# A change to a kernel

A Trainium2 kernel in raw Bass. Each change is traced through the code before it is run; then its result is given, and at the end why.

## The inputs

From the reference program:

~~~python
kernel_name = 'mk_early_fusion_d1_tok_img768_r4_316690'
~~~

The reference program's inputs, by name, type and shape:

~~~text
x: float32 [16, 3, 112, 112]
txt: float32 [16, 128, 192]
L0_tok_pl_w: float32 [192, 3, 16, 16]
L0_tok_pl_b: float32 [192]
L0_tok_pl_dw: float32 [192, 1, 3, 3]
L0_tok_pl_pw: float32 [192, 192, 1, 1]
L0_tok_pl_pwb: float32 [192]
L0_tok_pg_w1: float32 [192, 768, 1, 1]
L0_tok_pg_b1: float32 [192]
L0_tok_pg_dw: float32 [192, 1, 3, 3]
L0_tok_pg_pw: float32 [192, 192, 1, 1]
L0_tok_pg_pwb: float32 [192]
L0_tok_pg_w2: float32 [192, 192, 1, 1]
L0_tok_pg_b2: float32 [192]
L0_tok_alpha: float32 [1, 192, 1, 1]
L0_tok_f1_dw: float32 [192, 1, 3, 3]
L0_tok_f1_pw: float32 [192, 192, 1, 1]
L0_tok_f1_pwb: float32 [192]
L0_tok_f2_dw: float32 [192, 1, 3, 3]
L0_tok_f2_pw: float32 [192, 192, 1, 1]
L0_tok_f2_pwb: float32 [192]
L0_tok_f3_dw: float32 [192, 1, 3, 3]
L0_tok_f3_pw: float32 [192, 192, 1, 1]
L0_tok_f3_pwb: float32 [192]
L0_tok_ln_g: float32 [192]
L0_tok_ln_b: float32 [192]
L0_tok_cls: float32 [1, 1, 192]
L0_attn_w_qkv: float32 [192, 576]
L0_attn_b_qkv: float32 [576]
L0_attn_scale: float32 [12]
L0_attn_w_proj: float32 [192, 192]
L0_attn_b_proj: float32 [192]
L0_ffn_frac: float32 [2, 256]
L0_ffn_Wq: float32 [192, 192]
L0_ffn_bq: float32 [192]
L0_ffn_Wk: float32 [192, 192]
L0_ffn_bk: float32 [192]
L0_ffn_Wv: float32 [192, 192]
L0_ffn_bv: float32 [192]
L0_ffn_Wo: float32 [192, 192]
L0_ffn_bo: float32 [192]
L0_ffn_gamma: float32 []
L0_ffn_ln1_g: float32 [192]
L0_ffn_ln1_b: float32 [192]
L0_ffn_ln2_g: float32 [192]
L0_ffn_ln2_b: float32 [192]
L0_ffn_Wg: float32 [4, 192]
L0_ffn_bg: float32 [4]
L0_ffn_W1: float32 [4, 192, 768]
L0_ffn_b1: float32 [4, 768]
L0_ffn_W2: float32 [4, 768, 192]
L0_ffn_b2: float32 [4, 192]
~~~

## The kernel

This version passes the check below. Parts that the changes do not touch are left out, as marked.

~~~python
from contextlib import ExitStack
import numpy as np
import concourse.bass as bass
from concourse import mybir
F32 = mybir.dt.float32
BF16 = mybir.dt.bfloat16
F32R = mybir.dt.float32r
I32 = mybir.dt.int32
ALU = mybir.AluOpType
ACT = mybir.ActivationFunctionType
AX = mybir.AxisListType
B, D, HEADS, HD = 16, 192, 12, 16
HC = D // 2
HH = HEADS // 2
# ... lines 15 to 17 left out
NTXT = 128
NB = NI + 1
T = NTXT + NB
T2 = 2 * T
TP = NTXT + 64
# ... lines 23 to 35 left out
TERMS = 6
SROWS = TERMS * HD
XW = 3 * 128
XN = 2 * NTXT + 64 + NB
# ... lines 40 to 53 left out
CHAIN_STEPS = {"dve_tok": 15, "dve_front0": 19, "dve_front1": 10, "dve_norm1": 13, "dve_split": 8, "dve_max0": 8, "dve_max1": 8,
               "dve_out0": 1, "dve_out1": 1, "dve_x2": 27, "dve_moe": 16, "act_deviation": 2}
FILL = {
    "start": 4, "norm": 1, "query": 4, "key": 3, "value": 0, "kc": 2, "g": 2, "u": 1, "ss": 2,
# ... lines 58 to 60 left out
    "next query": 2,
}
FILL_A7 = {
    "start": 4, "norm": 4, "query": 4, "key": 0, "value": 0, "kc": 1, "g": 2, "u": 1, "ss": 2,
# ... lines 65 to 67 left out
    "next query": 2,
}
FILL_B7 = {
    "start": 0, "norm": 0, "query": 3, "key": 2, "value": 0, "kc": 0, "g": 0, "u": 0, "ss": 17,
# ... lines 72 to 74 left out
    "next query": 0,
}
WARM = {
    "norm": 4, "query": 9, "key": 6, "value": 0, "kc": 4, "g": 3, "u": 5, "ss": 4,
# ... lines 79 to 81 left out
    "next query": 9, "start": 0,
# ... lines 83 to 92 left out
def build(nc, a):
    ctx = ExitStack()
    with ctx:
# ... lines 96 to 113 left out
        masks = sb("masks", [128, T2], BF16)
# ... lines 115 to 132 left out
        kst = [sb(f"kst{s}", [128, HEADS, 2 * TP], BF16) for s in range(2)]
        va = [sb(f"va{s}", [128, 4, HEADS, VW]) for s in range(2)]
        PS = ctx.enter_context(nc.psum_tensor("PS", [128, 8, 512], F32))
        scr_q = [nc.dram_tensor(f"scr_q{s}", (2, 3, HD, HH * 2 * TP), BF16).ap() for s in range(2)]
        scr_k = [nc.dram_tensor(f"scr_k{s}", (2, 3, HD, HH * 2 * TP), BF16).ap() for s in range(2)]
# ... lines 138 to 141 left out
        with ExitStack() as tk:
# ... lines 143 to 146 left out
            masks_f = tsb("masks_f", [128, T2])
# ... lines 148 to 185 left out
            with nc.Block() as block:
# ... lines 187 to 271 left out
                def _(dve):
                    ch = Chain(dve, tdve, 0, 0)
                    for s in range(2):
                        nc.vector.memset(kst[s][SROWS:128, :, :], 1.0)
# ... lines 276 to 419 left out
        q32 = [sb(f"q32{s}", [HC, 2, 2, TP]) for s in range(2)]
        k32 = sb("k32", [HC, 2, 2, TP])
        rem = sb("rem", [HC, 2, 2, TP])
        qs = sb("qs", [HC, 2, 3, 2 * TP], BF16)
        ks = sb("ks", [HC, 2, 3, 2 * TP], BF16)
        qst = [sb(f"qst{s}", [128, HEADS, 2 * TP], BF16) for s in range(2)]
        mx = sb("mx", [128, 3, HEADS])
# ... lines 427 to 429 left out
        mrows = sb("mrows", [3 * HEADS, 2 * TP], BF16)
        probs = sb("probs", [128, PROB_UNITS, 3, T2])
# ... lines 432 to 446 left out
        flat_qst = qst[1][:].rearrange("p h j -> p (h j)").bitcast(F32)
        W1_PARTS = ((0, 0, 1536, flat_probs[:, 0:1536]), (0, 1536, 3072, flat_probs[:, 1536:3072]),
                    (1, 0, 2304, flat_qst[:, 0:2304]), (1, 2304, 3072, flat_probs[:, 3072:3840]))
        both = ("xn_ready xT_psum xT_ready q_psum q_f32 k_psum k_f32 v_psum v_ready q_split k_split "
                "q_stored k_stored q_stacked k_stacked s_psum s_used m_split mT_psum m_rows m_stacked e_psum e_done "
                "pv_psum o_ready oT_psum on_ready oc_psum oc_ready pr_psum pr_read res_ready").split()
        S = {(n, s): sem(f"{n}{s}") for n in both for s in range(2)}
# ... lines 454 to 460 left out
        def at(n, per, k):
            return n * per + k
        def chain(eng, name, r):
            return Chain(eng, S[name], CHAIN_STEPS[name], r)
        def text(t):
            return t[:, :, 0:2 * NTXT].rearrange("p h (b j) -> p h b j", b=2)
        def images(t, n=NB):
            return t[:, :, 2 * NTXT:XW].rearrange("p h (b j) -> p h b j", b=2)[:, :, :, 0:n]
# ... lines 469 to 539 left out
                elif not odd:
                    act.wait_ge(S["ct_psum"], at(m, 1, 1))
                    nc.scalar.copy(combT[:, 0:XN], PS[0:E, 4, 0:XN]).then_inc(S["ct_ready"], 1)
        class MoeDve(Moe):
            def expert(self, e):
                dve, m = self.eng, self.m
                if e == 0:
                    dve.wait_ge(S["comb_ready"], at(m, 1, 1))
                dve.wait_ge(S["h_used"], at(m, UNITS, FT * (e + 1)))
                for i in range(3):
                    ins = nc.vector.scalar_tensor_tensor(out=acc[:, i, :], in0=tile_psum((6, 7), i),
                                                         scalar=comb[:, i, e:e + 1], in1=(acc if e else x2)[:, i, :],
                                                         op0=ALU.mult, op1=ALU.add)
                ins.then_inc(S["y_used"], 1)
                dve.wait_ge(S["y_used"], at(m, E + 1, e + 1))
            def bias(self):
                dve, m = self.eng, self.m
                dve.wait_ge(S["bias_psum"], at(m, 1, 1))
                nc.vector.tensor_tensor(acc[:, 0:2, :], PS[:, 6, 0:2 * D].rearrange("p (i d) -> p i d", i=2), acc[:, 0:2, :],
                                        ALU.add)
                nc.vector.tensor_tensor(acc[:, 2, :], PS[:, 7, 0:D], acc[:, 2, :], ALU.add).then_inc(S["y_used"], 1)
                dve.wait_ge(S["y_used"], at(m, E + 1, E + 1))
            def step(self, u, odd):
                if u == UNITS and odd:
                    self.bias()
                elif u and u % FT == 0 and (odd or u == UNITS):
                    self.expert(u // FT - 1)
            def finish(self):
                dve, m = self.eng, self.m
                ch = chain(dve, "dve_moe", m)
                dve_moments(dve, ch, 1, acc)
                dve.wait_ge(S["stored"], at(m, 80, 1))
                ch.link(dve_scaled(1, acc, fin))
                ch.link(nc.vector.tensor_tensor(fin[:], fin[:], row(R_L2G, 3), ALU.mult))
                ch.link(nc.vector.tensor_tensor(fin[:], fin[:], row(R_L2B, 3), ALU.add))
                dve.wait_ge(S["fin_h1"], at(m, 1, 1))
                nc.vector.tensor_tensor(fin[:], fin[:], h1_fin[:], ALU.add).then_inc(S["fin_ready"], 1)
                ch.end()
        class NoMoe:
            def rest(self):
                pass
            def point(self, name, u=None):
                pass
            def finish(self):
                pass
        def pe_warm(n):
            for _ in range(n):
                nc.tensor.matmul(PS[:, 7, 0:T2], ident_bf[:], masks[:], start=True, stop=True)
        class WarmPe(NoMoe):
            def point(self, name, u=None):
                pe_warm(WARM[name] if u is None else WARM[name][u])
        def moe_of(cls, eng, m, fill):
            return NoMoe() if m is None else cls(eng, m, fill)
        def pe_turn_in(pe, s, r):
            pe.wait_ge(S["xn_ready", s], at(r, 1, 1))
            for h in range(2):
                for i in range(3):
                    ins = nc.tensor.transpose(PS[0:HC, front(s, r)[h], 128 * i:128 * i + 128], xn[s][:, i, HC * h:HC * h + HC],
                                              ident[:])
            ins.then_inc(S["xT_psum", s], 1)
        def pe_project(pe, banks, w, x, done):
            for m in range(2):
                for k in range(2):
                    ins = nc.tensor.matmul(PS[0:HC, banks[m], 0:XN], w_at[:, w, k, HC * m:HC * m + HC], x[:, k, 0:XN],
                                           start=(k == 0), stop=(k == 1))
            ins.then_inc(done, 1)
        def pe_tokens(banks, w, x, done):
            for i in range(3):
                for k in range(2):
                    ins = nc.tensor.matmul(tile_psum(banks, i), tile_cols(x, k, i), w_at[:, w, k, :],
                                           start=(k == 0), stop=(k == 1))
            ins.then_inc(done, 1)
        def pe_query(pe, s, r):
            pe.wait_ge(S["xT_ready", s], at(r, 1, 1))
            pe_project(pe, front(s, r), 4 * s, xT[s], S["q_psum", s])
        def pe_key(pe, s, r):
            if s:
                pe.wait_ge(S["xc_ready"], at(r, 1, 1))
            pe.wait_ge(S["q_f32", s], at(r, 1, 1))
            pe_project(pe, front(s, r), 4 * s + 1, xc if s else xT[0], S["k_psum", s])
# ... lines 620 to 654 stand in the diff
            plain_wait(pe)
            for i in range(3):
                src = mpart[:, i, :, :].rearrange("p c h -> p (c h)")
                ins = nc.tensor.transpose(PS[0:3 * HEADS, 3, 128 * i:128 * i + 128], src, ident[:])
            ins.then_inc(S["mT_psum", s], 1)
        def pe_exp_pass(pe, s, r, moe):
            pe.wait_ge(S["s_used", s], at(r, 3 * HH, 3 * HH))
            pe.wait_ge(S["m_stacked", s], at(r, 48, 48))
            for u in range(HH):
                pe_logits(pe, s, r, u, SROWS + 3, kst[s], qst[s], S["e_done", s], S["e_psum", s])
                moe.point(("exp", s), u)
                if u % 2 == 0 and u:
                    pe_values(pe, s, r, u // 2 - 1)
            pe_values(pe, s, r, HH // 2 - 1)
        def pe_values(pe, s, r, g):
            pe.wait_ge(S["e_done", s], at(r, 3 * HH, 6 * g + 6))
            if g:
                pe.wait_ge(S["o_ready", s], at(r, 3, g))
            for b in range(2):
                for i in range(2):
                    for q in range(4):
                        h = 4 * g + q
                        slot = h // 2 % PROB_UNITS
                        pr = probs[:, slot, h % 2, T * b:T * b + T] if i == 0 else \
                            probs[:, slot, 2, T * (h % 2):T * (h % 2) + T]
                        ins = nc.tensor.matmul(PS[32 * q:32 * q + VW, 3, T * b:T * b + T], va[s][:, 2 * i + b, h, :],
                                               pr, start=(i == 0), stop=(i == 1), skip_group_check=True)
            ins.then_inc(S["pv_psum", s], 1)
        def pe_out(pe, s, r, moe):
            pe.wait_ge(S["o_ready", s], at(r, 3, 3))
            for i in range(3):
                for g in range(3):
                    ins = nc.tensor.transpose(PS[:, i, 128 * g:128 * g + 128], osb[:, g, 128 * i:128 * i + 128], ident[:])
            ins.then_inc(S["oT_psum", s], 1)
            moe.point(("turn", s))
            pe.wait_ge(S["on_ready", s], at(r, 1, 1))
            for h in range(2):
                for i in range(3):
                    ins = nc.tensor.transpose(PS[0:HC, h, 128 * i:128 * i + 128], on[:, i, HC * h:HC * h + HC], ident[:])
            ins.then_inc(S["oc_psum", s], 1)
# ... lines 695 to 707 stand in the diff
            for h in range(2):
                for i in range(2):
                    for c in range(2):
                        half = slice(HC * h, HC * h + HC)
# ... lines 712 to 717 stand in the diff
                for c in range(2):
# ... lines 719 to 724 stand in the diff
                ins = nc.tensor.matmul(PS[0:HC, (2, 3)[h], 0:T2], same_head[:], rem[:, h, :, 0:T], start=True, stop=True)
            ins.then_inc(S["ss_psum"], 1)
        def pe_round(pe, a, b, nxt, m, fill):
            moe = WarmPe() if m is None else moe_of(MoePe, pe, m, fill)
            if m is not None:
                pe.wait_ge(S["w_split"], 1)
            moe.point("start")
# ... lines 732 to 754 stand in the diff
                pe_exp_pass(pe, 0, a, moe)
                moe.point(("out", 0))
                pe.wait_ge(S["e_done", 0], at(a, 3 * HH, 3 * HH))
            if b is not None:
                pe_max_pass(pe, 1, b, moe)
                moe.point(("split", 1))
                if a is not None:
                    pe.wait_ge(S["o_ready", 0], at(a, 3, 3))
                pe_max_rows(pe, 1, b)
                pe.wait_ge(S["m_rows", 1], at(b, 1, 1))
            if a is not None:
                pe_out(pe, 0, a, moe)
            moe.point(("rows", 1))
            if a is not None:
                pe.wait_ge(S["pr_read", 0], at(a, 1, 1))
            if b is not None:
                pe_exp_pass(pe, 1, b, moe)
                moe.point(("out", 1))
                pe.wait_ge(S["e_done", 1], at(b, 3 * HH, 3 * HH))
                pe_out(pe, 1, b, moe)
            if nxt is not None:
                pe_turn_in(pe, 0, nxt)
                moe.point("next turn")
                moe.point("next norm")
                pe_query(pe, 0, nxt)
                moe.point("next query")
                pe_key(pe, 0, nxt)
            moe.rest()
            if b is not None:
                pe.wait_ge(S["x2_ready"], at(b, 1, 1))
                for h in range(2):
                    for i in range(3):
                        ins = nc.tensor.transpose(PS[:, (2, 3)[h], 128 * i:128 * i + 128],
                                                  x2_wide[:, i, 128 * h:128 * h + 128], ident[:])
                ins.then_inc(S["x2T_psum"], 1)
            if nxt is not None:
                pe_value(pe, 0, nxt)
            if b is not None:
                pe.wait_ge(S["w_split"], 1)
                pe.wait_ge(S["x2T_lo"], at(b, 1, 1))
                for i in range(3):
                    o = 2 * E * i
                    for k, (x, plane) in enumerate(((x2T_hi, 0), (x2T_lo, 0), (x2T_hi, 1), (x2T_lo, 1))):
                        w = gate_b[:] if plane else gate_a[:].rearrange("p c e -> p (c e)")
                        ins = nc.tensor.matmul(PS[:, 2, o:o + (E if plane else 2 * E)], tile_cols(x, plane, i), w,
                                               start=(k == 0), stop=(k == 3), skip_group_check=True)
                ins.then_inc(S["gate_psum"], 1)
        def pe_first(pe):
            pe_warm(44)
            pe_turn_in(pe, 0, 0)
            pe_warm(4)
            pe_query(pe, 0, 0)
            pe_warm(9)
            pe_key(pe, 0, 0)
            pe_warm(7)
            pe_value(pe, 0, 0)
            pe_warm(56)
            pe_turn_in(pe, 0, 1)
            pe_warm(4)
            pe_query(pe, 0, 1)
            pe_warm(10)
            warm = WarmPe()
            pe.wait_ge(S["v_ready", 0], 1)
            pe_max_pass(pe, 0, 0, warm)
            pe_warm(15)
            pe_max_rows(pe, 0, 0)
            pe_key(pe, 0, 1)
            pe_warm(8)
            pe_exp_pass(pe, 0, 0, warm)
            pe.wait_ge(S["e_done", 0], 3 * HH)
            pe_warm(3)
            pe_out(pe, 0, 0, warm)
            pe_warm(4)
            pe.wait_ge(S["pr_read", 0], 1)
            pe_value(pe, 0, 1)
            pe_warm(14)
        def by_token(bank, half=slice(0, HC)):
            return (PS[half, bank, 0:2 * NTXT].rearrange("p (b j) -> p b j", b=2),
                    PS[half, bank, 2 * NTXT:XW].rearrange("p (b j) -> p b j", b=2)[:, :, 0:NB])
        def act_turn_in(act, s, r):
            act.wait_ge(S["xT_psum", s], at(r, 1, 1))
            first = front(s, r)[0]
            src = PS[0:HC, first:first + 2, 0:XW]
            nc.scalar.copy(xT[s][:], src).then_inc(S["xT_ready", s], 1)
        def act_query(act, s, r):
            act.wait_ge(S["q_psum", s], at(r, 1, 1))
            for h in range(2):
                for src, c in zip(by_token(front(s, r)[h]), (slice(0, NTXT), slice(NTXT, T))):
# ... lines 843 to 849 left out
        def act_key(act, s, r, before):
# ... lines 851 to 853 left out
            for h in range(2):
                for src, c in zip(by_token(front(s, r)[h]), (slice(0, NTXT), slice(NTXT, T))):
# ... lines 856 to 860 left out
        def act_max_rows(act, s, r):
            act.wait_ge(S["mT_psum", s], at(r, 1, 1))
            v = mrows[:].rearrange("p (b j) -> p b j", b=2)
            nc.scalar.copy(v[:, :, 0:NTXT], PS[0:3 * HEADS, 3, 0:256].rearrange("p (b j) -> p b j", b=2))
            nc.scalar.copy(v[:, :, NTXT:TP], PS[0:3 * HEADS, 3, 256:384].rearrange("p (b j) -> p b j", b=2))\
                .then_inc(S["m_rows", s], 1)
        def act_exp_pass(act, s, r, moe):
            for u in range(HH):
                if u == PROB_UNITS:
                    act.wait_ge(S["pv_psum", s], at(r, 3, 1))
                for bank in range(3):
                    act.wait_ge(S["e_psum", s], at(r, 3 * HH, 3 * u + bank + 1))
                    nc.scalar.activation(probs[:, u % PROB_UNITS, bank, :], PS[:, bank, 0:T2], ACT.Exp)\
# ... lines 874 to 877 left out
            act_values(act, s, r, HH // 2 - 1)
        def act_values(act, s, r, g):
            act.wait_ge(S["pv_psum", s], at(r, 3, g + 1))
            o = PS[:, 3, 0:T2].rearrange("p (b j) -> p b j", b=2)
            nc.scalar.copy(osb[:, g, 0:2 * NTXT].rearrange("p (b j) -> p b j", b=2), o[:, :, 0:NTXT])
            nc.scalar.copy(osb[:, g, 2 * NTXT:XW].rearrange("p (b j) -> p b j", b=2)[:, :, 0:NB], o[:, :, NTXT:T])\
# ... lines 884 to 889 left out
        def act_deviation(act, b, moe):
# ... lines 891 to 898 left out
            z = rem[:, :, :, 0:T]
            nc.scalar.activation(z, PS[0:HC, 2:4, 0:T2].rearrange("p h (b j) -> p h b j", b=2), ACT.Ln, bias=1e-18,
                                 scale=1.0 / (T - 1)).then_inc(S["ss_read"], 1)
# ... lines 902 to 906 left out
        def act_round(act, a, b, nxt, m, fill):
            moe = moe_of(MoeAct, act, m, fill)
            moe.point("start")
            if b is not None:
# ... lines 911 to 913 left out
                moe.point("query")
# ... lines 915 to 919 left out
            if a is not None:
                for u in range(HH):
# ... lines 922 to 927 left out
            if b is not None:
                for u in range(HH):
# ... lines 930 to 940 left out
            if nxt is not None:
# ... lines 942 to 945 left out
                moe.point("next query")
# ... lines 947 to 969 left out
            for i in range(3):
                ins = nc.vector.bn_stats(stat[:, n, i, :], x[:, i, :])
            ch.link(ins)
            plain_wait(dve)
            for i in range(3):
                ins = nc.vector.bn_aggr(mv[:, n, i, :], stat[:, n, i, :])
            ch.link(ins)
            ch.link(nc.vector.tensor_scalar(lsc[n][:, 0, :], mv[:, n, :, 1], EPS, None, ALU.add))
            root(ch, lsc[n][:])
        def dve_scaled(n, x, y):
            for i in range(3):
                ins = nc.vector.tensor_scalar(y[:, i, :], x[:, i, :], mv[:, n, i, 0:1], lsc[n][:, 2, i:i + 1],
                                              ALU.subtract, ALU.mult)
            return ins
        def dve_split(ch, x, parts, done):
            v = [parts[:, :, c].rearrange("p h (b j) -> p h b j", b=2)[:, :, :, 0:T] for c in range(3)]
            ch.link(nc.vector.tensor_copy(v[0], x[:, :, :, 0:T]))
            ch.link(nc.vector.tensor_tensor(rem[:, :, :, 0:T], x[:, :, :, 0:T], v[0], ALU.subtract))
            ch.link(nc.vector.tensor_copy(v[1], rem[:, :, :, 0:T]))
            nc.vector.tensor_tensor(v[2], rem[:, :, :, 0:T], v[1], ALU.subtract).then_inc(done, 1)
        def dve_value(dve, s, r):
            dve.wait_ge(S["v_psum", s], at(r, 1, 1))
            bv = R_FBV if s else R_BV
            bias = rows[:, bv:bv + 1, :].rearrange("p i (h d) -> p i h d", d=HD)
            nc.vector.tensor_tensor(va[s][:, 0:2, :, 0:HD], PS[:, front(s, r)[0], 0:2 * D].rearrange("p (i h d) -> p i h d", i=2, d=HD),
                                    bias.to_broadcast([128, 2, HEADS, HD]), ALU.add)
            for b in range(2):
                t = slice(64 * b, 64 * b + NB)
                ins = nc.vector.tensor_tensor(va[s][t, 2 + b, :, 0:HD],
                                              PS[t, front(s, r)[1], 0:D].rearrange("p (h d) -> p h d", d=HD),
                                              rows[t, bv, :].rearrange("p (h d) -> p h d", d=HD), ALU.add)
            ins.then_inc(S["v_ready", s], 1)
        def dve_front0(dve, r):
            ch = chain(dve, "dve_front0", r)
            if isinstance(r, int) and r == 1:
                dve.wait_ge(S["txt_early"], 64)
            else:
                dve.wait_ge(S["txt_in"], 64 if isinstance(r, int) and r == 0 else at(r, 64, 0))
            dve.wait_ge(S["img_in"], at(r, 2, 2))
            dve_moments(dve, ch, 0, h_in(r))
            dve_scaled(0, h_in(r), xn[0]).then_inc(S["xn_ready", 0], 1)
            def splits(before):
                dve.wait_ge(S["q_f32", 0], at(r, 1, 1))
                if before is not None:
                    dve.wait_ge(S["q_stored", 1], at(before, 16, 16))
                dve_split(ch, q32[0], qs, S["q_split", 0])
                dve.wait_ge(S["q_split", 0], at(r, 1, 1))
                dve.wait_ge(S["k_f32", 0], at(r, 1, 1))
                if before is not None:
                    dve.wait_ge(S["k_stored", 1], at(before, 16, 16))
                dve_split(ch, k32, ks, S["k_split", 0])
                ch.end()
            return splits
        def tok_norm(dve, lo, hi):
            ch = chain(dve, "dve_tok", 1 if lo else 0)
            for q in range(lo, hi):
                ins = nc.vector.bn_stats(tstat[:, q, :], img_tok[:, q, :])
            ch.link(ins)
            for q in range(lo, hi):
                ins = nc.vector.bn_aggr(tmv[:, q, :], tstat[:, q, :])
            ch.link(ins)
            sc = tsc[:, :, lo:hi]
            ch.link(nc.vector.tensor_scalar(sc[:, 0, :], tmv[:, lo:hi, 1], EPS, None, ALU.add))
            root(ch, sc)
            for q in range(lo, hi):
                ins = nc.vector.tensor_scalar(img_tok[:, q, :], img_tok[:, q, :], tmv[:, q, 0:1], tsc[:, 2, q:q + 1],
                                              ALU.subtract, ALU.mult)
            ch.link(ins)
            x = img_tok[:, lo:hi, :]
            if not lo:
                dve.wait_ge(S["ld_gain"], 16)
            ch.link(nc.vector.tensor_tensor(x, x, tok_gain[:, 0:1, :].to_broadcast([128, hi - lo, D]), ALU.mult))
            nc.vector.tensor_tensor(x, x, tok_gain[:, 1:2, :].to_broadcast([128, hi - lo, D]), ALU.add)\
                .then_inc(S["tok_ready"], 1)
            ch.end()
        def dve_norm1(dve, r):
            ch = chain(dve, "dve_norm1", r)
            dve.wait_ge(S["res_ready", 0], at(r, 1, 1))
            dve_moments(dve, ch, 2, h1)
            ch.end()
# ... lines 1050 to 1056 stand in the diff
            ch.link(nc.vector.tensor_reduce(xbar[:, 1], images(xT[1]), AX.X, ALU.add))
            ch.link(nc.vector.tensor_tensor(xbar[:, 0], xbar[:, 0], xbar[:, 1], ALU.add))
            ch.link(nc.vector.tensor_scalar(xbar[:, 0], xbar[:, 0], 1.0 / T, None, ALU.mult))
            mean = xbar[:, 0].unsqueeze(3)
            nc.vector.tensor_tensor(text(xc), text(xT[1]), mean.to_broadcast([HC, 2, 2, NTXT]), ALU.subtract)
# ... lines 1062 to 1067 stand in the diff
            if a is not None:
                dve.wait_ge(S["k_stored", 0], at(a, 16, 16))
            dve_split(ch, k32, ks, S["k_split", 1])
            moe.point("key")
# ... lines 1072 to 1087 stand in the diff
                ch.link(nc.vector.scalar_tensor_tensor(out=q32[1][:, :, :, 0:T], in0=q32[1][:, :, :, 0:T],
                                                       scalar=chan[:, C_GAMMA:C_GAMMA + 1], in1=rem[:, :, :, 0:T],
                                                       op0=ALU.mult, op1=ALU.mult))
                if a is not None:
                    dve.wait_ge(S["q_stored", 0], at(a, 16, 16))
# ... lines 1093 to 1106 stand in the diff
            for c in range(3):
                ch.link(nc.vector.tensor_copy(mbf[:], mneg[:]))
                ins = nc.vector.tensor_copy(mpart[:, :, c, :], mbf[:])
                if c < 2:
                    ch.link(ins)
                    ch.link(nc.vector.tensor_tensor(mneg[:], mneg[:], mbf[:], ALU.subtract))
            ins.then_inc(S["m_split", s], 1)
            ch.end()
        def dve_out(dve, s, r, moe):
            ch = chain(dve, f"dve_out{s}", r)
            dve.wait_ge(S["oT_psum", s], at(r, 1, 1))
            o = PS[:, 0:3, 0:384].rearrange("p i (h c) -> p i h c", c=32)
            ch.link(nc.vector.reciprocal(rs[:].unsqueeze(3), o[:, :, :, HD:HD + 1]))
            nc.vector.tensor_tensor(on[:].rearrange("p i (h d) -> p i h d", d=HD), o[:, :, :, 0:HD],
                                    rs[:].unsqueeze(3).to_broadcast([128, 3, HEADS, HD]), ALU.mult)\
                .then_inc(S["on_ready", s], 1)
            moe.point(("turn", s))
            moe.point(("back", s))
            dve.wait_ge(S["pr_psum", s], at(r, 1, 1))
            out, res, bo = (x2, xn[1], R_BO) if s else (h1, h_in(r), R_BP)
            if s == 0 and not (isinstance(r, int) and r == 0):
                dve.wait_ge(S["h1_kept"], at(r, 1, 0))
            for i, (lo, hi) in enumerate(((0, 2), (2, 3))):
                src = PS[:, (2, 3)[i], 0:(hi - lo) * D].rearrange("p (i d) -> p i d", d=D)
                ins = nc.vector.tensor_tensor(out[:, lo:hi, :], src, row(bo, hi - lo), ALU.add)
            ins.then_inc(S["pr_read", s], 1)
            dve.wait_ge(S["pr_read", s], at(r, 1, 1))
            nc.vector.tensor_tensor(out[:], out[:], res[:], ALU.add).then_inc(S["res_ready", s], 1)
            ch.end()
        def dve_gate(dve, b, ch):
            dve.wait_ge(S["gate_psum"], at(b, 1, 1))
            parts = PS[:, 2, 0:6 * E].rearrange("p (i c e) -> p i c e", c=2, e=E)
            ch.link(nc.vector.tensor_tensor(gl[:], parts[:, :, 0], bg[:].unsqueeze(1).to_broadcast([128, 3, E]), ALU.add))
            nc.vector.tensor_tensor(gl[:], parts[:, :, 1], gl[:], ALU.add).then_inc(S["gate_used"], 1)
            dve.wait_ge(S["gate_used"], at(b, 1, 1))
            ch.link(nc.vector.tensor_reduce(gs[:, :, 0], gl[:], AX.X, ALU.max))
            nc.vector.tensor_tensor(gl[:], gl[:], gs[:, :, 0:1].to_broadcast([128, 3, E]), ALU.subtract)\
                .then_inc(S["gl_ready"], 1)
            dve.wait_ge(S["ge_ready"], at(b, 1, 1))
            ch.link(nc.vector.tensor_reduce(gs[:, :, 0], gl[:], AX.X, ALU.add))
            ch.link(nc.vector.reciprocal(gs[:, :, 1], gs[:, :, 0]))
            ch.link(nc.vector.tensor_tensor(gl[:], gl[:], gs[:, :, 1:2].to_broadcast([128, 3, E]), ALU.mult))
            mine, other = gl[:].unsqueeze(3).to_broadcast([128, 3, E, E]), gl[:].unsqueeze(2).to_broadcast([128, 3, E, E])
            ch.link(nc.vector.tensor_tensor(cmp1[:], other, mine, ALU.is_gt))
            ch.link(nc.vector.tensor_tensor(cmp2[:], other, mine, ALU.is_equal))
            ch.link(nc.vector.tensor_tensor(cmp2[:], cmp2[:],
                                            lower[:].rearrange("p (i e) -> p i e", e=E).unsqueeze(1).to_broadcast([128, 3, E, E]),
                                            ALU.mult))
            ch.link(nc.vector.tensor_tensor(cmp1[:], cmp1[:], cmp2[:], ALU.add))
            ch.link(nc.vector.tensor_reduce(comb[:], cmp1[:], AX.X, ALU.add))
            ch.link(nc.vector.tensor_scalar(comb[:], comb[:], 1.5, None, ALU.is_lt))
            nc.vector.tensor_tensor(comb[:], comb[:], gl[:], ALU.mult).then_inc(S["comb_ready"], 1)
            ch.end()
        def dve_round(dve, a, b, nxt, m, fill):
            moe = moe_of(MoeDve, dve, m, fill)
# ... lines 1162 to 1175 stand in the diff
            if a is not None:
                moe.point(("rows", 0))
                for u in range(HH):
                    moe.point(("exp", 0), u)
                moe.point(("out", 0))
            if b is not None:
                dve_max_pass(dve, 1, b, moe)
                moe.point(("split", 1))
            if a is not None:
                dve_out(dve, 0, a, moe)
                norm1 = dve_norm1(dve, a)
            moe.point(("rows", 1))
            if b is not None:
                for u in range(HH):
                    moe.point(("exp", 1), u)
                moe.point(("out", 1))
            if nxt is not None:
                splits = dve_front0(dve, nxt)
            if b is not None:
                dve_out(dve, 1, b, moe)
                if nxt is not None:
                    moe.point("next turn")
                ch = chain(dve, "dve_x2", b)
                dve.wait_ge(S["res_ready", 1], at(b, 1, 1))
                dve_moments(dve, ch, 0, x2)
                ch.link(dve_scaled(0, x2, x2))
                ch.link(nc.vector.tensor_tensor(x2, x2, row(R_L1G, 3), ALU.mult))
                ch.link(nc.vector.tensor_tensor(x2_wide[:, :, D:D + DB], x2[:, :, 128:D], row(R_L1B, 3)[:, :, 128:D], ALU.add))
                nc.vector.tensor_tensor(x2, x2, row(R_L1B, 3), ALU.add).then_inc(S["x2_ready"], 1)
            if nxt is not None:
                moe.point("next norm")
            if a is not None:
                norm1()
            if nxt is not None:
                moe.point("next query")
                splits(b)
            moe.rest()
            if b is not None:
                dve.wait_ge(S["x2T_ready"], at(b, 1, 1))
                nc.vector.tensor_tensor(x2T_lo[:], PS[:, 2:4, 0:XW], x2T_hi[:], ALU.subtract).then_inc(S["x2T_lo"], 1)
            if nxt is not None:
                dve_value(dve, 0, nxt)
            if b is not None:
                dve_gate(dve, b, ch)
            if b is None and a is None:
                moe.finish()
        def dve_first(dve):
            none = NoMoe()
            tok_norm(dve, 0, 1)
            splits = dve_front0(dve, 0)
            tok_norm(dve, 1, PAIRS)
            splits(None)
            dve_value(dve, 0, 0)
            splits = dve_front0(dve, 1)
            dve_weights(dve)
            dve_max_pass(dve, 0, 0, none)
            dve.wait_ge(S["q_stored", 0], 16)
            dve.wait_ge(S["k_stored", 0], 16)
            splits(None)
            dve_out(dve, 0, 0, none)
            dve_norm1(dve, 0)()
            dve_value(dve, 0, 1)
        def image(pool, r):
            for b in range(2):
                t = slice(64 * b, 64 * b + NI)
                nc.gpsimd.tensor_copy(h_in(r)[t, 2, :], img_tok[t, r, :]).then_inc(S["img_in"], 1)
                pool.wait_ge(S["img_in"], at(r, 2, b + 1))
                plain_wait(pool)
        def act_weights(act):
            act.wait_ge(S["raw_in"], 16 * len(W1_PARTS))
            for rest, lo, hi, raw in W1_PARTS:
                nc.scalar.copy((w1_rest if rest else w1_hi)[:, lo:hi], raw).then_inc(S["w_cast"], 1)
        def dve_weights(dve):
            ch = chain(dve, "dve_split", 0)
            ch.link(nc.vector.tensor_copy(gate_a[:, 0, :], gate_w[:, 0, :]))
            ch.link(nc.vector.tensor_copy(gate_b[:], gate_w[:, 1, :]))
            ch.link(nc.vector.tensor_tensor(gate_a[:, 1, :], gate_w[:, 0, :], gate_a[:, 0, :], ALU.subtract))
            ch.link(nc.vector.tensor_tensor(gate_b[DB:128], gate_w[DB:128, 1, :], gate_b[DB:128], ALU.subtract))
            for n, (rest, lo, hi, raw) in enumerate(W1_PARTS):
                dve.wait_ge(S["w_cast"], n + 1)
# ... lines 1256 to 1283 left out
        def stack_store(sp, s, r, which):
# ... lines 1285 to 1288 left out
            sp.dma_start(scr.rearrange("h c d (g j) -> (d g) h c j", g=HH), x[:]).then_inc(S[f"{which}_stored", s], 16)
        def stack_load(sp, s, r, which):
            scr, st = (scr_q[s], qst[s]) if which == "q" else (scr_k[s], kst[s])
# ... lines 1292 to 1298 left out
        def stack_max(sp, s, r):
            sp.wait_ge(S["m_rows", s], at(r, 1, 1))
            for c in range(3):
                sp.dma_start(qst[s][SROWS + c:SROWS + c + 1, :, :], mrows[HEADS * c:HEADS * c + HEADS, :])\
                    .then_inc(S["m_stacked", s], 16)
        def store_pair(sp, m):
            sp.wait_ge(S["fin_ready"], at(m, 1, 1))
            out = a["out"][m]
            sp.dma_start(out[:, NB:T, :].rearrange("b t d -> t b d"), fin[:, 0:2, :]).then_inc(S["stored"], 16)
# ... lines 1308 to 1342 left out
        with nc.Block() as block:
# ... lines 1344 to 1368 left out
            def _(dve):
                nc.vector.memset(PS[:, 3, :], 0.0)
                for x in (qs, ks):
                    v = x[:].rearrange("p h c (b j) -> p (h c b) j", b=2)[:, :, T:TP]
# ... lines 1373 to 1378 left out
            def _(pool):
# ... lines 1380 to 1382 left out
                nc.gpsimd.memset(osb[:, :, 2 * NTXT:XW], 1.0)
# ... lines 1384 to 1402 left out
def _layout(i):
    f = {k: np.asarray(v) for k, v in i.items()}
    def halves(v):
        return np.reshape(v, (2, HC)).T
    def chunk(m, r=HC):
        return np.reshape(m, (-1, r, m.shape[-1])).transpose(1, 0, 2)
    turn = np.arange(D).reshape(2, HH, HD).transpose(0, 2, 1).reshape(-1)
    o = {}
    o["x_cols"] = chunk(f["x"].reshape(B, CIN, G7, PATCH, G7, PATCH).transpose(1, 3, 5, 0, 2, 4).reshape(-1, NPOS), 128)
    o["pl_cols"] = chunk(f["L0_tok_pl_w"].reshape(D, -1).T, 128)
# ... lines 1413 to 1429 left out
    pws = [f[f"L0_tok_{n}_pw"].reshape(D, D).T for n in ("pl", "pg", "f1", "f2", "f3")] + [f["L0_tok_pg_w2"].reshape(D, D).T]
    o["w_pw"] = np.stack([chunk(w) for w in pws], 1)
    wqkv = f["L0_attn_w_qkv"]
    ws = [wqkv[:, 0:D][:, turn], wqkv[:, D:2 * D][:, turn], wqkv[:, 2 * D:], f["L0_attn_w_proj"],
          f["L0_ffn_Wq"].T[:, turn], f["L0_ffn_Wk"].T[:, turn], f["L0_ffn_Wv"].T, f["L0_ffn_Wo"].T]
# ... lines 1435 to 1441 left out
    masks = np.zeros((128, T2), np.float32)
    for j in range(128):
        masks[j, [j, NTXT + j]] = BIG
    for b in range(2):
        for j in range(NI):
            masks[64 * b + j, [2 * NTXT + j, 2 * NTXT + NB + j]] = BIG
    o["masks"] = masks
    head = np.arange(HC) % HH
# ... lines 1450 to 1453 left out
    gate = f["L0_ffn_Wg"].T
    o["gate_w"] = np.stack([gate[:128], np.concatenate([gate[128:], gate[128:]])], 1)
    o["b1"] = f["L0_ffn_b1"].reshape(UNITS, 128).T
# ... lines 1457 to 1461 left out
    o["txt"] = f["txt"].reshape(PAIRS, 2, NTXT, D)
    return {k: np.ascontiguousarray(v) for k, v in o.items()}
def kernel(**inputs):
# ... lines 1465 to 1469 left out
    aps["out"] = nc.dram_tensor("out", (PAIRS, 2, T, D), F32, kind="ExternalOutput").ap()
    build(nc, aps)
    r = _run(nc, [{f"in_{k}": v for k, v in arrays.items()}], core_ids=[0])
    return r.results[0]["out"].reshape(B, T, D)
~~~

## The check

Each version is built for the chip and then run in the instruction-level simulator with its race detector on. The run must end, and the outputs must be finite and agree with the reference within bounds. A version can fail by a data race, a semaphore race, a deadlock, NaN or inf, wrong values, a read of memory that it has not written, or a refusal by the build. The simulator fills memory that was never written with NaN and refuses most reads of bytes that still belong to an earlier tile. The race detector takes semaphore waits and drains, with what follows from them, as order. Queue order serves between TensorE's matmuls and transposes, except in the row-tile case below; on another engine it does not order a compute instruction's write after an earlier compute instruction's read, whatever the distance. It also counts as data races, when nothing orders them, two engines on one PSUM bank and 32-partition quadrant, reads included; two matmuls from different row tiles of one tiling mode into one bank and quadrant; and two Pool instructions in which different Q7 cores both read or both write the same 16 partitions, the cores being counted from each operand's start partition. A wait on an engine's compute instruction covers its earlier compute instructions. Most reads of SBUF or PSUM bytes last written under another tensor's name are refused, padding included.

## Change 1, to the kernel above

~~~diff
--- before.py
+++ after.py
@@ -620,35 +620,39 @@
         def pe_value(pe, s, r):
             pe.wait_ge(S["k_f32", s], at(r, 1, 1))
             pe_tokens(front(s, r), 4 * s + 2, xT[s], S["v_psum", s])
-        def pe_logits(pe, s, r, u, rows_, still, move, read, filled):
+        def pe_logits(pe, s, r, u, rows_, still, move, read, filled, first=0):
             for bank in range(3):
                 if u:
                     pe.wait_ge(read, at(r, 3 * HH, 3 * u - 2 + bank))
                 if bank < 2:
                     h = 2 * u + bank
                     for b in range(2):
-                        ins = nc.tensor.matmul(PS[:, bank, T * b:T * b + T], still[0:rows_, h, TP * b:TP * b + NTXT],
+                        ins = nc.tensor.matmul(PS[:, first + bank, T * b:T * b + T], still[0:rows_, h, TP * b:TP * b + NTXT],
                                                move[0:rows_, h, TP * b:TP * b + T], start=(b == 0), stop=(s == 1),
                                                skip_group_check=True)
                 else:
                     for g in range(2):
                         for b in range(2):
-                            ins = nc.tensor.matmul(PS[64 * b:64 * b + 64, 2, T * g:T * g + T],
+                            ins = nc.tensor.matmul(PS[64 * b:64 * b + 64, first + 2, T * g:T * g + T],
                                                    still[0:rows_, 2 * u + g, TP * b + NTXT:TP * b + TP],
                                                    move[0:rows_, 2 * u + g, TP * b:TP * b + T], start=(g == 0),
                                                    stop=(s == 1),
                                                    skip_group_check=True)
                 if s == 0:
-                    own = PS[:, bank, 0:T2].rearrange("p (b j) -> p b j", b=2)
+                    own = PS[:, first + bank, 0:T2].rearrange("p (b j) -> p b j", b=2)
                     own, m = (own[:, :, 0:NTXT], masks[:, 0:2 * NTXT]) if bank < 2 else (own[:, :, NTXT:T], masks[:, 2 * NTXT:T2])
                     ins = nc.tensor.matmul(own, ident_bf[:], m.rearrange("p (b j) -> p b j", b=2), start=False, stop=True,
                                            skip_group_check=True)
                 ins.then_inc(filled, 1)
-        def pe_max_pass(pe, s, r, moe):
+        def pe_stacked(pe, s, r):
             pe.wait_ge(S["q_stacked", s], at(r, 16 * len(Q_RUNS), 16 * len(Q_RUNS)))
             pe.wait_ge(S["k_stacked", s], at(r, 16 * len(K_RUNS), 16 * len(K_RUNS)))
+        def pe_max_unit(pe, s, r, u, first=0):
+            pe_logits(pe, s, r, u, SROWS, qst[s], kst[s], S["s_used", s], S["s_psum", s], first)
+        def pe_max_pass(pe, s, r, moe):
+            pe_stacked(pe, s, r)
             for u in range(HH):
-                pe_logits(pe, s, r, u, SROWS, qst[s], kst[s], S["s_used", s], S["s_psum", s])
+                pe_max_unit(pe, s, r, u)
                 moe.point(("max", s), u)
         def pe_max_rows(pe, s, r):
             pe.wait_ge(S["m_split", s], at(r, 1, 1))
@@ -695,13 +699,14 @@
             moe.point(("back", s))
             pe.wait_ge(S["oc_ready", s], at(r, 1, 1))
             pe_tokens((2, 3), 4 * s + 3, oT, S["pr_psum", s])
-        def pe_deviation(pe, b, moe):
+        def pe_deviation(pe, b, moe, unit):
             for h in range(2):
                 for b_ in range(2):
                     o = D * b_ + HC * h
                     nc.tensor.transpose(PS[:, 0, o:o + HC], k32[:, h, b_, 0:NTXT], ident[0:HC, 0:HC])
                     ins = nc.tensor.transpose(PS[0:NB, 1, o:o + HC], k32[:, h, b_, NTXT:T], ident[0:HC, 0:HC])
             ins.then_inc(S["kc_psum"], 1)
+            unit(3)
             moe.point("kc")
             pe.wait_ge(S["kc_ready"], at(b, 1, 1))
             pe.wait_ge(S["v_ready", 1], at(b, 1, 1))
@@ -712,6 +717,7 @@
                         x = kct[0:NB, 2 + c, half] if i else kct[:, c, half]
                         ins = nc.tensor.matmul(PS[0:HC, 2 + c, half], x, x, start=(i == 0), stop=(i == 1))
             ins.then_inc(S["g_psum"], 1)
+            unit(4)
             moe.point("g")
             pe.wait_ge(S["g_ready"], at(b, 1, 1))
             for h in range(2):
@@ -719,6 +725,7 @@
                     ins = nc.tensor.matmul(PS[0:HC, h, T * c:T * c + T], gsb[:, 2 * c + h, :], q32[1][:, h, c, 0:T],
                                            start=True, stop=True)
             ins.then_inc(S["u_psum"], 1)
+            unit(5)
             moe.point("u")
             pe.wait_ge(S["prod_ready"], at(b, 1, 1))
             for h in range(2):
@@ -732,23 +739,34 @@
             if b is not None:
                 if m is not None:
                     pe.wait_ge(S["gate_used"], at(b, 1, 0))
+                beside = m is None
+                def unit(u):
+                    if beside:
+                        pe_max_unit(pe, 0, a, u, 4)
                 pe_turn_in(pe, 1, b)
+                if beside:
+                    pe_stacked(pe, 0, a)
+                    pe.wait_ge(S["v_ready", 0], at(a, 1, 1))
+                unit(0)
                 moe.point("norm")
                 pe_query(pe, 1, b)
+                unit(1)
                 moe.point("query")
                 pe_key(pe, 1, b)
+                unit(2)
                 moe.point("key")
                 pe_value(pe, 1, b)
                 moe.point("value")
                 if a is not None:
                     pe.wait_ge(S["v_ready", 0], at(a, 1, 1))
-                pe_deviation(pe, b, moe)
+                pe_deviation(pe, b, moe, unit)
                 moe.point("ss")
                 pe.wait_ge(S["ss_read"], at(b, 1, 1))
             if a is not None:
                 if b is None:
                     pe.wait_ge(S["v_ready", 0], at(a, 1, 1))
-                pe_max_pass(pe, 0, a, moe)
+                if m is not None:
+                    pe_max_pass(pe, 0, a, moe)
                 moe.point(("split", 0))
                 pe_max_rows(pe, 0, a)
                 moe.point(("rows", 0))
@@ -1050,7 +1068,7 @@
             def scaled():
                 dve_scaled(2, h1, xn[1]).then_inc(S["xn_ready", 1], 1)
             return scaled
-        def dve_front1(dve, r, a, moe, last):
+        def dve_front1(dve, r, a, moe, last, units):
             ch = chain(dve, "dve_front1", r)
             dve.wait_ge(S["xT_ready", 1], at(r, 1, 1))
             nc.vector.tensor_reduce(xbar[:, 0], text(xT[1]), AX.X, ALU.add)
@@ -1062,6 +1080,8 @@
             nc.vector.tensor_tensor(images(xc, 64), images(xT[1], 64), mean.to_broadcast([HC, 2, 2, 64]),
                                     ALU.subtract).then_inc(S["xc_ready"], 1)
             last.finish()
+            for u in units[0:3]:
+                dve_max_unit(dve, 0, a, u, 4)
             moe.point("norm")
             moe.point("query")
             dve.wait_ge(S["k_f32", 1], at(r, 1, 1))
@@ -1072,16 +1092,22 @@
             dve_value(dve, 1, r)
             moe.point("value")
             moe.point("kc")
+            for u in units[3:4]:
+                dve_max_unit(dve, 0, a, u, 4)
             dve.wait_ge(S["g_psum"], at(r, 1, 1))
             for c in range(2):
                 ins = nc.vector.tensor_tensor(gsb[:, 2 * c:2 * c + 2, :], PS[0:HC, 2 + c, 0:D].rearrange("p (h c) -> p h c", h=2),
                                               same_head[:].unsqueeze(1).to_broadcast([HC, 2, HC]), ALU.mult)
             ins.then_inc(S["g_ready"], 1)
+            for u in units[4:5]:
+                dve_max_unit(dve, 0, a, u, 4)
             moe.point("g")
             dve.wait_ge(S["u_psum"], at(r, 1, 1))
             dve.wait_ge(S["k_split", 1], at(r, 1, 1))
             nc.vector.tensor_tensor(rem[:, :, :, 0:T], PS[0:HC, 0:2, 0:T2].rearrange("p h (b j) -> p h b j", b=2),
                                     q32[1][:, :, :, 0:T], ALU.mult).then_inc(S["prod_ready"], 1)
+            for u in units[5:6]:
+                dve_max_unit(dve, 0, a, u, 4)
             moe.point("u")
             def query(a):
                 dve.wait_ge(S["qf_ready"], at(r, 1, 1))
@@ -1093,14 +1119,18 @@
                 dve_split(ch, q32[1], qs, S["q_split", 1])
                 ch.end()
             return query
+        def dve_max_unit(dve, s, r, u, first=0):
+            for g in range(3):
+                dve.wait_ge(S["s_psum", s], at(r, 3 * HH, 3 * u + g + 1))
+                out = mx[:, 0:2, 2 * u + g] if g < 2 else mx[:, 2, 2 * u:2 * u + 2]
+                nc.vector.tensor_reduce(out, PS[:, first + g, 0:T2].rearrange("p (b j) -> p b j", b=2), AX.X, ALU.max)\
+                    .then_inc(S["s_used", s], 1)
         def dve_max_pass(dve, s, r, moe):
             for u in range(HH):
-                for g in range(3):
-                    dve.wait_ge(S["s_psum", s], at(r, 3 * HH, 3 * u + g + 1))
-                    out = mx[:, 0:2, 2 * u + g] if g < 2 else mx[:, 2, 2 * u:2 * u + 2]
-                    nc.vector.tensor_reduce(out, PS[:, g, 0:T2].rearrange("p (b j) -> p b j", b=2), AX.X, ALU.max)\
-                        .then_inc(S["s_used", s], 1)
+                dve_max_unit(dve, s, r, u)
                 moe.point(("max", s), u)
+            dve_max_split(dve, s, r)
+        def dve_max_split(dve, s, r):
             ch = chain(dve, f"dve_max{s}", r)
             dve.wait_ge(S["s_used", s], at(r, 3 * HH, 3 * HH))
             ch.link(nc.vector.tensor_scalar(mneg[:], mx[:], -1.0, None, ALU.mult))
@@ -1162,14 +1192,17 @@
             last = moe_of(MoeDve, dve, None if m is None or isinstance(m, int) and m == 0 else m - 1, fill)
             moe.point("start")
             if b is not None:
-                query = dve_front1(dve, b, a, moe, last)
+                query = dve_front1(dve, b, a, moe, last, tuple(range(HH)) if m is None else ())
                 if a is None:
                     query(a)
                 moe.point("ss")
             else:
                 last.finish()
             if a is not None:
-                dve_max_pass(dve, 0, a, moe)
+                if m is None:
+                    dve_max_split(dve, 0, a)
+                else:
+                    dve_max_pass(dve, 0, a, moe)
                 moe.point(("split", 0))
             if b is not None and a is not None:
                 query(a)
~~~

### Trace

1. The hunks in order.
- `pe_logits` gains `first=0`. Output banks become `first+0`, `first+1`, `first+2`; operands and waits stay as they were.
- `pe_max_pass` splits into `pe_stacked` (waits on `q_stacked`, `k_stacked`) and `pe_max_unit`.
- `pe_deviation` gains `unit`, called with 3, 4 and 5 after the `kc_psum`, `g_psum` and `u_psum` increments.
- `pe_round` sets `beside = m is None`. Units 0, 1 and 2 follow turn-in, query and key, in banks 4 to 6. The later `pe_max_pass` is skipped when m is None.
- `dve_front1` gains `units`: three after `xc_ready`, then one after the value, one after `g_ready`, one after `prod_ready`.
- `dve_max_pass` splits into `dve_max_unit` (reads `first+g`, writes `mx`, increments `s_used`) and `dve_max_split`.
- `dve_round` passes `tuple(range(HH))` or `()`, and calls only `dve_max_split` when m is None.

2. Which rounds change? `pe_first` finishes stream 0 of round 0 and prepares stream 0 of round 1, so the round with m None has a=1, b=0. With `a` None, `at(None,...)` would raise. The calling lines are left out, but `pe_first` leaves exactly a=1 pending. In other rounds `first=0`, `units=()` and the full pass give the old sequence: `unit` returns without emitting.

3. Are all units issued once? HC=96, HH=6. PE emits u=0,1,2 in `pe_round` and 3,4,5 in `pe_deviation`. DVE consumes `units[0:3]`, `[3:4]`, `[4:5]`, `[5:6]`, also 0 to 5. Each unit adds 3 to `s_psum` and 3 to `s_used`, 18 in all. From a base of 18 for r=1 the final value is 36, which meets `dve.wait_ge(S["s_used", s], at(r, 3 * HH, 3 * HH))` and the same wait in `pe_exp_pass`. The counts close.

4. Can the interleaving deadlock? Values are relative to the base.
- PE turns in stream 1, waits for the stacks and `v_ready` 0, and issues unit 0. `dve_first` ends with `dve_value(dve, 0, 1)`, so `v_ready` comes from before the round. PE then issues the query.
- Unit 1 waits `s_used` >= 1, 2, 3. DVE has incremented `xc_ready`, which depends only on `xT_ready` 1, and reduces unit 0.
- `pe_key` waits `xc_ready`, already given before the DVE units, and `q_f32` 1, from ACT after `q_psum`. Unit 2 waits 4, 5, 6, met by DVE's unit 1.
- DVE finishes unit 2 and waits `k_f32` 1. That follows `pe_key`, which PE issued before unit 2. No cycle there.

5. Middle and last trips. PE sends `v_psum` 1 and `kc_psum`, then unit 3 waits 7, 8, 9, all from unit 2. DVE reaches unit 3 after `dve_value(dve, 1, r)`, whose `v_psum` PE gave earlier. PE then waits `v_ready` 1, which DVE increments before unit 3. After `g_psum`, unit 4 waits 10 to 12, from DVE's unit 3, which stands ahead of its `g_psum` wait. DVE forms `g_ready` before its unit 4, so PE's `g_ready` wait after its unit 4 is served. Unit 5 waits 13 to 15, from DVE's unit 4, ahead of the `u_psum` wait. `prod_ready` precedes DVE's unit 5, so PE's final wait is served. Closed.

6. Does `pe_stacked` before the query close a cycle through the SP queue? It needs `q_stacked` and `k_stacked` of stream 0, round 1. The DVE splits for round 1 run in `dve_first` before `dve_out`. The SP round order and `stack_load`'s waits are left out. If SP waited on stream 1's `k_split` before loading stream 0, this would hang; the printed lines show stream 0's sources ready much earlier. Nothing printed forms that cycle, so it stays a residual risk.

7. Does anything else use banks 4 to 6 then? `front` is left out. In `pe_first`, `pe_key(pe, 0, 1)` is followed by `pe_exp_pass(pe, 0, 0, warm)` in banks 0 to 3, with `pe_value(pe, 0, 1)` later; so `front(0, 1)` may well lie in 4 to 6. The last reader there is `dve_value`, whose increment is `v_ready`. The new `pe.wait_ge(S["v_ready", 0], at(a, 1, 1))` stands before unit 0. The earlier q and k reads by ACT are covered by PE's waits on `q_f32` and `k_f32`.

8. Stream 1's front banks: could they be 4 to 6, so that `unit(0)` overwrites xT before ACT copies it? `pe_turn_in(pe, 1, b)` had no wait on `v_ready` 0, only deviation, in banks 0 and 1, did. The steady state has `gate_used` (bank 2) awaited before turn-in, and `g_psum` in banks 2 and 3 waits `v_ready` 1. That fits `front(1, r)` = banks 2 and 3. Warm matmuls stay in `PS[:, 7, 0:T2]`. MoE work is absent when m is None. So only PE writes and DVE reads touch 4 to 6.

9. PE rewriting a bank while DVE reads it? For u=2, bank 0, the wait is `3*2-2+0` = 4, the increment of unit 1, g=0, the last reader of that bank. Bank 2 waits 6, unit 1, g=2. The reuse is per bank and exact. PE into bank 5 while DVE reads bank 4 is no collision: the Trainium skill's PSUM page makes the hazard per bank and quadrant.

10. PSUM contents and bits. T=178, T2=356 columns, within 512. In bank 4, b=0 starts over all four quadrants, b=1 writes columns 178 to 355 with cleared bits, and the mask matmul accumulates on written columns. In bank 6, each b writes 64 partitions, two whole quadrants, with `start=(g == 0)`. All 128 partitions and 356 columns are written before DVE reads them. The clear covers bank by written quadrants, as the PSUM page states, so banks 0 to 3 keep their bits.

11. `mx` reuse: the round 0 read into `mneg` went through `ch.link` and the chain's later steps, waited before new units write. `mx` has no other writer until `dve_max_pass(dve, 1, b, moe)`, after `dve_max_split`'s links. RAW into `mneg` is closed by the 18-count wait. The front1 chain has the same links as before; units use `s_used` only.

12. The removed pass came after `ss_read`. Exp in banks 0 to 2 still follows `ss_read`, and banks 0 and 1 were read before `prod_ready`. `pe_max_rows` in bank 3 follows `ss_read` too. In the max units `pe_logits` reads `qst[0]` rows 0:96 only, while `stack_max` writes rows from 96 after `m_rows`. Banks 4 to 6 next serve MoE in the following round, after PE has passed `m_split` and `s_used` = 18. Closed.

13. Weighing: counts, waits, banks and bits all close in the printed lines. The riskiest new access is unit 0's matmul into banks 4 to 6 over the value projection of stream 0, closed by the `v_ready` 0 wait in front of it. What remains is the hidden SP order and `front`. The forecast is a pass.

Verdict before the run: it passes the check (chance of passing: 84 in 100).

### Result

The version passed the check.

## Why change 1 passed

A near version failed with a data race:

~~~text
PsumBankConflict: PSUM bank conflict (core 0): PE WRITE(PS) and the earlier DVE READ(PS) both use PSUM bank 4, partitions 0-31, and nothing orders them: the earlier instruction is DVE instruction #298 and engine PE is only synchronized with DVE instructions through #297.
Prior Instruction I-10073 : DVE TensorTensor wait:S[v_psum0]>=2 out=[dt.float32@va0_set:[[816, 128], [17, 24], [1, 16]]] in=[dt.float32@PS_set+2048:[[4096, 128], [1, 384]], dt.float32@rows_set:[[1536, 128], [0, 2], [1, 192]]] op=AluOpType.add 
[cut]
~~~

From that version to this one:

~~~diff
--- before.py
+++ after.py
@@ -744,7 +744,8 @@
                     if beside:
                         pe_max_unit(pe, 0, a, u, 4)
+                pe_turn_in(pe, 1, b)
                 if beside:
                     pe_stacked(pe, 0, a)
-                pe_turn_in(pe, 1, b)
+                    pe.wait_ge(S["v_ready", 0], at(a, 1, 1))
                 unit(0)
                 moe.point("norm")
~~~

The order most easily lost is between stream 0's value projection for round 1 and the early logits. `pe_max_unit(pe, 0, a, u, 4)` puts unit 0 in `PS[:, first + bank, ...]`, that is banks 4 to 6, while `dve_value(dve, 0, 1)` may still be reading its projection.

The near version's message names that DVE read: `in=[dt.float32@PS_set+2048:...]`, and 2048 / 512 columns is bank 4. Its `wait:S[v_psum0]>=2` fits round 1. The PE writer is not printed; it is likely unit 0's first matmul. PE was ordered only after DVE #297, one short of the read at #298. `pe_stacked` waits on stacking DMAs, which say nothing of the value add, and the older `v_ready` wait stands before `pe_deviation`, after units 0 to 2.

This version adds `pe.wait_ge(S["v_ready", 0], at(a, 1, 1))` before `unit(0)`. `dve_value` increments `v_ready` on its last add, and by the check's stated rule a wait on a compute instruction covers that engine's earlier compute instructions, so both value banks are free. The Trainium skill's PSUM page makes the bank and quadrant the unit of collision.

Later reuse is held by `3 * u - 2 + bank`: each bank waits for its own previous reduction. The moved `pe_turn_in` is not what the message concerns; its separate effect was not run.

On a chip. No chip run of this version is shown, and a pass in the simulator leaves that open.

The trace in hindsight. The forecast was right. Step 7 decided it: it named `dve_value` as the last reader and the new `v_ready` wait as the order. Its guess that `front(0, 1)` "may well lie in 4 to 6" is confirmed for the first bank, since the message gives bank 4.

Step 8 is false in "only deviation, in banks 0 and 1, did". The old code also waited on `v_ready` 0 under `if b is None`, and `pe_deviation` writes banks 2 and 3 as well.

The counts hold: unit 2 waits 4 to 6, unit 5 waits 13 to 15, and the count stands at 36 after round 1, of which that round adds 18.

Step 6 rested on the left-out SP order, step 8 on the left-out `front`, and step 10's 178 on the left-out `NI`. The pass settles the feared hang and overlap in the simulator only.

To carry over. When matmuls are moved earlier into other PSUM banks, find the last access to those banks, read or write, on each other engine and check that a wait that covers it, or other order that follows from waits and drains, stands before the first moved matmul, not merely later in the same round.
